# A change to a kernel

A Trainium2 kernel in raw Bass. Each change is traced through the code before it is run; then its result is given, and at the end why.

## The inputs

The reference program's inputs, by name, type and shape:

~~~text
x: float32 [2048, 128]
adj: float32 [2048, 2048]
L0_gnn_W_proj: float32 [128, 128]
L0_gnn_b_proj: float32 [128]
L0_gnn_W_gcn: float32 [128, 128]
L0_gnn_b_gcn: float32 [128]
L0_ffn_Wg: float32 [128, 8]
L0_ffn_bg: float32 [8]
L0_ffn_bias: float32 [8]
L0_ffn_W1: float32 [8, 128, 256]
L0_ffn_b1: float32 [8, 256]
L0_ffn_W2: float32 [8, 256, 128]
L0_ffn_b2: float32 [8, 128]
L1_gnn_w: float32 [128, 128]
L1_ffn_ln1_w: float32 [128]
L1_ffn_ln2_w: float32 [128]
L1_ffn_wq: float32 [128, 128]
L1_ffn_wk: float32 [64, 128]
L1_ffn_wv: float32 [64, 128]
L1_ffn_wo: float32 [128, 128]
L1_ffn_router_w: float32 [8, 128]
L1_ffn_w1: float32 [8, 341, 128]
L1_ffn_w2: float32 [8, 128, 341]
L1_ffn_w3: float32 [8, 341, 128]
~~~

## The kernel

This version passes the check below. Parts that the changes do not touch are left out, as marked.

~~~python
from contextlib import ExitStack
import concourse.bass as bass
from concourse import mybir
F32 = mybir.dt.float32
F16 = mybir.dt.float16
BF16 = mybir.dt.bfloat16
I32 = mybir.dt.int32
ALU = mybir.AluOpType
ACT = mybir.ActivationFunctionType
AX_X = mybir.AxisListType.X
P = 128
T = 2048
D = 128
NT = T // P
CW = 512
NC = T // CW
TPC = CW // P
# ... lines 18 to 29 left out
NKV = 2
HD = 32
SX = 32.0
SW = 256.0
SH = 8.0
SQ = 8.0
STAGE = 99
class Chain:
    def __init__(self, eng, sem):
        self.eng, self.sem, self.done, self.here = eng, sem, 0, 0
# ... lines 40 to 44 left out
    def turn(self, i, per):
# ... lines 46 to 55 left out
def program(nc, x_in, adj_t, adj_in, w_proj, b_proj, w_gcn, b_gcn, f0_wg, f0_bg, f0_bias, f0_w1, f0_b1,
            f0_w2, f0_b2, g1_w, ln1, ln2, wq, wk, wv, wo, w_router, f1_w1, f1_w2, f1_w3, cos_t, sin_t, out):
    with ExitStack() as ctx:
# ... lines 59 to 62 left out
        A = sb("A", [P, NT, T])
# ... lines 64 to 66 left out
        R = sb("R", [P, 5 * T])
        xT = sb("xT", [P, T])
        ident = sb("ident", [P, P])
# ... lines 70 to 73 left out
        wmat = sb("wmat", [P, 3, P])
# ... lines 75 to 79 left out
        bst = sb("bst", [P, NT, 6])
# ... lines 81 to 84 left out
        dis = sb("dis", [P, NT])
# ... lines 86 to 120 left out
        hagg = R[:, 0:2 * CW].rearrange("p (b t) -> p b t", b=2)
        zs = R[:, 2 * CW:4 * CW].rearrange("p (b t) -> p b t", b=2)
        ez = R[:, 4 * CW:6 * CW].rearrange("p (b t) -> p b t", b=2)
        frow = R[:, 6 * CW:8 * CW].rearrange("p (b t) -> p b t", b=2)
        cos_sb = R[:, 2 * T:3 * T]
        sin_sb = R[:, 3 * T:4 * T]
# ... lines 127 to 130 left out
        WQ, WQR, WK, WKR, WV, WR = 0, 128, 256, 320, 384, 448
        o += 456
        A16 = A[:, :, :].bitcast(F16)
        KQ = 3 * HD
        def slot(c, j, n=1):
            return A[:, j:j + n, CW * c:CW * c + CW]
# ... lines 137 to 142 left out
        def values(t, kv):
            o = CW * (t // TPC) + NKV * HD * (t % TPC) + HD * kv
            return A[:, 3, o:o + HD]
        def q16(c, part):
            return half(c, 4, part)
        def k16(c, part):
            return half(c, 5, part)[0:NKV * HD]
        rope = slot(0, 6, 6)
        yT = slot(1, 6, 4)
        o_sb, d_sb, r_sb = (A[:, j, CW:2 * CW] for j in (10, 11, 12))
        Pb = slot(3, 6, 8).rearrange("p (b h) t -> p b h t", b=2)
        o = 3 * CW
        pm = A[:, 15, o:o + NH * TPC * NC].rearrange("p (h q b) -> p h q b", h=NH, q=TPC)
        o += NH * TPC * NC
        m32 = A[:, 15, o:o + 16].rearrange("p (h q) -> p h q", h=NH)
        m16 = A[:, 15, o + 16:o + 24].bitcast(F16).rearrange("p (h q) -> p h q", h=NH)
        o = 4 * T + 848
        ident_b = R[:, o:o + 64].bitcast(BF16)
        ident_h = R[:, o + 64:o + 128].bitcast(F16)
        mask_ts = R[:, o + 128:o + 192].bitcast(BF16)
        mask_st = R[:, o + 192:o + 256].bitcast(BF16)
        v13 = A[:, 6:10, 2 * CW:2 * CW + H1].rearrange("p (s m) h -> p s m h", s=2)
        v2 = A[:, 10:12, 2 * CW:2 * CW + 3 * D].rearrange("p s (k d) -> p s k d", k=3)
# ... lines 166 to 179 left out
        th, tl = xT16[:, 0:T], xT16[:, T:2 * T]
        ps = ctx.enter_context(nc.psum_tensor("ps", [P, 8, CW], F32))
# ... lines 182 to 247 left out
        s_hagg = sem("gnn1_aggregate_copied")
        s_z = sem("gnn1_product")
        s_zn = sem("gnn1_negative_part")
        s_ez = sem("gnn1_exp_ready")
        s_x3 = sem("gnn1_added")
        s_attw = sem("attention_weights_loaded")
        s_attws = sem("attention_weights_split")
        s_hn = sem("attention_rows_ready")
        s_qp = sem("query_product")
        s_kp = sem("key_product")
        s_vp = sem("value_product")
        s_qr = sem("query_rotated")
        s_kr = sem("key_rotated")
        s_qhi = sem("query_high_ready")
        s_khi = sem("key_high_ready")
        s_V = sem("values_ready")
        s_qlo = sem("query_low_ready")
        s_klo = sem("key_low_ready")
        s_mc = sem("masks_made")
        s_stack = [sem(f"queries_keys_stacked_chunk{i}") for i in range(NC)]
        s_rm = sem("row_max_bank_filled")
        s_rmf = sem("row_max_bank_read")
# ... lines 270 to 280 left out
        s_thi = sem("layer1_high_ready")
# ... lines 282 to 298 left out
        def first_step(c, j):
            return j == TPC * c + TPC - 1
        def last_step(c, j):
            return j == (TPC * c - 1 if c else 0)
        def max_units(c):
            return [("max", t, h, b) for t in range(TPC * c, TPC * c + TPC) for h in range(NH) for b in range(c + 1)]
# ... lines 305 to 311 stand in the diff
        unit_no = {}
        for what in max_units(0) + neg_units(0):
            unit_no[what] = len(unit_no)
# ... lines 315 to 329 stand in the diff
                        unit_no[what] = len(unit_no)
        for name in ("out", "tr", "logit"):
            unit_no[(name, NC - 1)] = len(unit_no)
        TAIL_BANK = 7
        EARLY, LATE = slice(0, NT - TPC), slice(NT - TPC, NT)
# ... lines 335 to 341 stand in the diff
        small = [
            (wmat[:, 2, :], g1_w), (cols[:, 1:2], b_gcn), (cols[:, 2:3], ln1), (cols[:, 3:4], ln2),
            (wg32[:, :], f0_wg), (gbias[:, 0, :], f0_bg.partition_broadcast(P)),
            (gbias[:, 1, :], f0_bias.partition_broadcast(P)), (b2_sb[:, :], f0_b2),
# ... lines 346 to 349 left out
        def pick(chain, dve, n, L, lg):
# ... lines 351 to 358 left out
            if n == 0:
                chain(dve.scalar_tensor_tensor(out=lg[:, 5], in0=hot, scalar=NEG, in1=L, op0=ALU.mult, op1=ALU.add))
        def combine_weights(chain, eng, w1, w2, lg):
            bc = lambda v: v.unsqueeze(2).broadcast_to([P, NT, 8])
            chain(eng.tensor_tensor(lg[:, 6], lg[:, 3], bc(w1), ALU.mult))
# ... lines 364 to 366 left out
        def _(sp):
# ... lines 368 to 370 left out
            for j in range(NT):
                sp.dma_start(A[:, j, :], adj_t[j]).then_inc(s_A[j], 16)
# ... lines 373 to 392 left out
            if STAGE >= 3:
                sp.wait_ge(s_add0, E0 * NC + 2)
                for dst, src in ((cos_sb, cos_t), (sin_sb, sin_t)):
                    for h in range(NH):
                        sp.dma_start(dst[HD * h:HD * h + HD, :], src).then_inc(s_attw, 16)
                for dst, src in ((wq32, wq), (wk32, wk), (wv32, wv), (wo32, wo), (wr32, w_router)):
                    sp.dma_start(dst, src).then_inc(s_attw, 16)
# ... lines 400 to 406 left out
            if STAGE >= 4:
                for c in range(NC):
                    for done, src, dst, heads, order in ((s_qlo, q16, queries, NH, (0, 1, 0)), (s_klo, k16, keys, NKV, (0, 0, 1))):
                        sp.wait_ge(done, c + 1)
# ... lines 411 to 425 left out
            else:
# ... lines 427 to 430 left out
                else:
                    sp.wait_ge(s_x3, NC)
# ... lines 433 to 435 left out
        def _(pool):
# ... lines 437 to 455 left out
            for j in range(1, NT):
                pool.wait_ge(s_A[j], 16)
                pool.tensor_tensor(asum, A[:, 0, :] if j == 1 else asum, A[:, j, :], ALU.add).then_inc(s_asum, 1)
# ... lines 459 to 470 left out
            def split_expert0(s, count, free):
# ... lines 472 to 479 left out
                pool.tensor_tensor(w1l[:, s], st_w1[:, s], w1h[:, s], ALU.subtract).then_inc(s_w1s, 1)
                chain(times(flat0(w2h, s), flat0(st_w2, s), 1))
                pool.tensor_tensor(w2l[:, s], st_w2[:, s], w2h[:, s], ALU.subtract).then_inc(s_w2, 1)
# ... lines 483 to 490 left out
            pool.tensor_tensor(dis[:, :], sm[:, 11, :], neg_half[:, :], ALU.pow).then_inc(s_dis, 1)
# ... lines 492 to 501 left out
            pool.tensor_copy(ident_h[:, :], ident[:, :]).then_inc(s_mc, 1)
            pool.wait_ge(s_mc, 1)
            for g in range(NC):
# ... lines 505 to 507 left out
                pool.tensor_tensor(rd[:, w], rstd[:, w], dis[:, w], ALU.mult).then_inc(s_rstd, 1)
            if STAGE < 4:
                return
            for g in range(NC):
# ... lines 512 to 522 left out
                last.then_inc(s_mc, 1)
                pool.wait_ge(s_mc, g + 2)
            pool.memset(v2[:, :, 2, :], 0.0).then_inc(s_tail, 1)
            chain(pool.tensor_scalar(factor[:, 3:4], cols[:, 3:4], SW, None, ALU.mult))
            def split_expert1(s, count, free):
# ... lines 528 to 533 left out
                pool.tensor_tensor(v13l[:, s], v13[:, s], v13h[:, s], ALU.subtract).then_inc(s_w13, 1)
                chain(times(flat0(v2h, s), flat0(v2, s), 1))
                pool.tensor_tensor(v2l[:, s], v2[:, s], v2h[:, s], ALU.subtract).then_inc(s_w22, 1)
# ... lines 537 to 549 left out
        def _(act):
            for dst, src in first:
                act.dma_start(dst, src).then_inc(s_first, 16)
            for dst, src in small:
                act.dma_start(dst, src).then_inc(s_small, 16)
# ... lines 555 to 561 left out
            def features(done):
                for g in range(NC):
                    act.activation(xT[:, CW * g:CW * g + CW], ps[:, g, :], ACT.Relu, bias=cols[:, 1:2]).then_inc(done, 1)
# ... lines 565 to 567 left out
            with many_entries(act):
                with act.Fori(0, NT) as i:
                    act.wait_ge(g_sq, i + 1)
                    act.activation(f_row, f_row, ACT.Tanh).then_inc(g_tanh, 1)
                    for q in range(4):
                        act.wait_ge(g_tr, 4 * i + q + 1)
                        act.wait_ge(g_mm, 4 * i + q + 1)
                        act.activation(rT[:, q % 2, :], ps[:, 6 + q % 2, :], ACT.Copy).then_inc(g_cp, 1)
                act.wait_ge(g_mm, 4 * NT + 2)
                features(g_feat)
            def high_parts(n):
                g = n % NC
                act.wait_ge(s_tr, NC + n + 1)
                act.activation(xh[:, CW * g:CW * g + CW], ps[:, n % 2 + 6, :], ACT.Copy, scale=SX).then_inc(s_xhi, 1)
# ... lines 582 to 586 left out
            def relu(i, gg, k):
# ... lines 588 to 591 left out
                act.activation(h32[:, u % 4, :], ps[:, H_BANKS[u % 4], :], ACT.Relu, bias=b1[:, s, k:k + 1],
                               scale=1.0 / (SX * SW))
                act.activation(hh_hi[:, gg % 4, k, :], ps[:, H_BANKS[u % 4], :], ACT.Relu, bias=b1s[:, s, k:k + 1],
                               scale=SH / (SX * SW)).then_inc(s_relu, 1)
            def bias2_copy(half):
                act.wait_ge(s_cT, half + 1)
                act.activation(combT[:, 2 * CW * half:2 * CW * half + 2 * CW], ps[0:8, 4:6, :], ACT.Copy).then_inc(s_cTc, 1)
# ... lines 599 to 613 left out
            if STAGE < 3:
                return
            def aggregate_copy(c):
                act.wait_ge(s_agg1, c + 1)
                if c >= 2:
                    act.wait_ge(s_z, c - 1)
                act.activation(hagg[:, c % 2, :], ps[:, c % 2, :], ACT.Copy).then_inc(s_hagg, 1)
            def elu_exp(c):
                act.wait_ge(s_zn, c + 1)
                act.activation(ez[:, c % 2, :], ez[:, c % 2, :], ACT.Exp).then_inc(s_ez, 1)
            def high1(c):
                act.wait_ge(s_tr1, c + 1)
                act.activation(th[:, CW * c:CW * c + CW], ps[:, 3, :], ACT.Copy, scale=SX).then_inc(s_thi, 1)
            def high_queries(c):
                act.wait_ge(s_qr, c + 1)
                act.activation(q16(c, 0), rope[:, 2, :], ACT.Copy).then_inc(s_qhi, 1)
            def values_and_high_keys(c):
# ... lines 631 to 636 stand in the diff
                for c in range(NC):
                    aggregate_copy(c)
                    elu_exp(c)
# ... lines 640 to 656 stand in the diff
            def router_exp(n, w):
                act.wait_ge(s_route, n * ROUTE_STEPS + 2)
                act.activation(lg1[:, 2, w], lg1[:, 1, w], ACT.Exp).then_inc(s_re, 1)
            for n, (c, j) in enumerate(steps):
                t0 = max(0, P * (j - TPC * c))
                for pair in range(2):
                    act.wait_ge(s_st, 2 * n + pair + 1)
                    if n >= 2:
                        act.wait_ge(s_pv, n - 1)
                    act.activation(Pb[:, n % 2, 2 * pair:2 * pair + 2, t0:CW], ps[:, 2 * pair:2 * pair + 2, t0:CW], ACT.Exp,
                                   scale=1.0 / (SQ * SQ * float(HD) ** 0.5)).then_inc(s_p, 1)
# ... lines 668 to 673 stand in the diff
                    act.wait_ge(s_pv, n + 1)
                    act.activation(o_sb, ps[:, 6, :], ACT.Copy)
                    act.activation(d_sb, ps[:, 7, :], ACT.Copy).then_inc(s_od, 1)
            act.sem_inc(s_silu, 3)
            def silu(i, u):
# ... lines 679 to 682 left out
                act.activation(silu_sb[0:r, k, :], ps[0:r, k, :], ACT.Silu, scale=1.0 / (SX * SW)).then_inc(s_silu, 1)
            def high_hidden(i, u):
# ... lines 685 to 688 left out
                act.activation(g_hi(gg % 4, k)[0:r], g32[0:r, u % 6, :], ACT.Copy).then_inc(s_ghi, 1)
# ... lines 690 to 703 left out
        def _(pe):
# ... lines 705 to 713 left out
            for g in range(NC):
                pe.wait_ge(s_pre_ev, g + 1)
                pe.matmul(ps[:, 4 + g, :], wmat[:, 0, :], xT[:, CW * g:CW * g + CW], start=True, stop=True).then_inc(s_h2p, 1)
# ... lines 717 to 736 left out
            pe.transpose(ps[0:1, 6, 0:P], cnt[:, 0:1], ident[:, :]).then_inc(s_cmT, 1)
# ... lines 738 to 849 left out
            if STAGE < 3:
                return
            def aggregate(c):
                if c == 0:
                    pe.wait_ge(s_xn, 3 * NC)
                if c >= 2:
                    pe.wait_ge(s_hagg, c - 1)
                for j in range(NT):
                    if STAGE >= 4:
                        if c >= 2 and j == 0:
# ... lines 860 to 867 stand in the diff
                        q = j % TPC
                        pe.matmul(ps[:, c % 2, P * q:P * q + P], G[:, j, :], ident[:, :], start=(j == 0), stop=False,
                                  skip_group_check=True)
                    last = pe.matmul(ps[:, c % 2, :], G[:, j, :], A[:, j, CW * c:CW * c + CW],
                                     start=(j == 0 and c > 0), stop=(j == NT - 1), skip_group_check=True)
                last.then_inc(s_agg1, 1)
            def times_w(c):
                pe.wait_ge(s_hagg, c + 1)
                if c:
                    pe.wait_ge(s_x3, c)
                for q in range(TPC):
                    last = pe.matmul(ps[:, 2, P * q:P * q + P], hagg[:, c % 2, P * q:P * q + P], wmat[:, 2, :],
                                     start=True, stop=True)
                last.then_inc(s_z, 1)
            def transposed_rows(c):
                pe.wait_ge(s_hn, c + 1)
                if c:
                    pe.wait_ge(s_V, c)
                for q in range(TPC):
                    last = pe.transpose(ps[:, 3, P * q:P * q + P], frow[:, c % 2, P * q:P * q + P], ident[:, :])
                last.then_inc(s_tr1, 1)
            def product3(dst, w0, w1, g):
                for n, (b, a) in enumerate(((0, th), (0, tl), (1, th))):
                    last = pe.matmul(dst, watt[:, b, w0:w1], a[:, CW * g:CW * g + CW], start=(n == 0), stop=(n == 2))
                return last
            def query_products(c):
                if c == 0:
                    pe.wait_ge(s_attws, 1)
                else:
                    pe.wait_ge(s_kr, c)
# ... lines 898 to 918 stand in the diff
                    pe.wait_ge(s_rmf, n if bank == TAIL_BANK else n - 1)
                if what[0] == "max":
                    _, t, h, b = what
                    if (t % TPC, h, b) == (0, 0, 0):
# ... lines 923 to 928 stand in the diff
                    last = pe.matmul(ps[:, bank, 0:width], queries(t // TPC, h)[0:KQ, P * (t % TPC):P * (t % TPC) + P],
                                     keys(b, h // (NH // NKV))[0:KQ, 0:width], start=not diagonal, stop=True,
                                     skip_group_check=True)
                elif what[0] == "neg":
                    _, c, h = what
                    pe.wait_ge(s_m, c + 1)
                    for q in range(TPC):
                        last = pe.matmul(ps[KQ:KQ + 1, bank, P * q:P * q + P], m16[:, h, q:q + 1], ident_h[:, :],
                                         start=True, stop=True)
                elif what[0] == "out":
                    c = what[1]
                    pe.wait_ge(s_yT, c + 1)
                    for q in range(TPC):
                        last = pe.matmul(ps[:, bank, P * q:P * q + P], yT[:, c, P * q:P * q + P], wo32, start=True, stop=True)
                elif what[0] == "tr":
                    c = what[1]
# ... lines 945 to 950 stand in the diff
                    for q in range(TPC):
                        t = TPC * c + q
                        for m, (a, b) in enumerate(((th, 0), (tl, 0), (th, 1))):
# ... lines 954 to 959 stand in the diff
                k = j - TPC * c
# ... lines 961 to 966 stand in the diff
                    pe.matmul(ps[:, h, t0:t0 + P], ident_b[:, :], mask_st[:, :], start=True, stop=False,
                              skip_group_check=True)
                last = pe.matmul(ps[:, h, t0:CW], keys(j // TPC, h // (NH // NKV))[0:KQ + 1, P * (j % TPC):P * (j % TPC) + P],
                                 queries(c, h)[0:KQ + 1, t0:CW], start=k < 0, stop=True, skip_group_check=True)
                if h % 2:
                    last.then_inc(s_st, 1)
            def weigh(n, bank, heads):
# ... lines 974 to 979 stand in the diff
                    kv = h // (NH // NKV)
                    w = values(j, kv) if bank == 6 else ones[:, :]
                    last = pe.matmul(ps[HD * h:HD * h + HD, bank, t0:CW], w, Pb[:, n % 2, h, t0:CW],
# ... lines 983 to 1003 stand in the diff
                todo = [what for what in units_at[step] if filled_by_pe(what)]
                ends = last_step(*step) and n + 1 < len(steps)
                parts = [4, 5, 6, 7, 0, 1, 2, 3] if ends else list(range(8))
                among = 4 if ends else 8
                done = 0
                for turn, part in enumerate(parts):
                    upto = min(len(todo), -(-len(todo) * (turn + 1) // among))
                    for what in todo[done:upto]:
                        unit(what)
                    done = upto
                    if part >= NH:
                        weigh(n, 6 + (part - NH) // 2, (0, 1) if part % 2 == 0 else (2, 3))
                    elif n + 1 < len(steps):
# ... lines 1017 to 1044 left out
            pe.wait_ge(s_rmf, unit_no[("logit", NC - 2)] + 1)
# ... lines 1046 to 1052 left out
            pe.wait_ge(s_rmf, unit_no[("logit", NC - 1)] + 1)
# ... lines 1054 to 1063 left out
        def _(dve):
# ... lines 1065 to 1067 left out
            def statistics(g, src):
                for t in range(TPC * g, TPC * g + TPC):
                    last = dve.bn_stats(bst[:, t, :], src[:, t, :])
                chain(last)
                for t in range(TPC * g, TPC * g + TPC):
                    last = dve.bn_aggr(mv[:, t, :], bst[:, t, :])
                chain(last)
                dve.tensor_scalar(ve[:, TPC * g:TPC * g + TPC], mv[:, TPC * g:TPC * g + TPC, 1], EPS_LN, None,
                                  ALU.add).then_inc(s_var, 1)
# ... lines 1077 to 1148 left out
            for g in range(NC):
                dve.wait_ge(s_ftr, g + 1)
                dve.tensor_tensor(x[:, TPC * g:TPC * g + TPC, :].rearrange("p a d -> p (a d)"), ps[:, 6 + g % 2, :],
                                  x[:, TPC * g:TPC * g + TPC, :].rearrange("p a d -> p (a d)"), ALU.add).then_inc(s_x1, 1)
# ... lines 1153 to 1161 left out
            def low_parts(n):
                g = n % NC
                dve.wait_ge(s_xhi, n + 1)
                dve.scalar_tensor_tensor(out=xl[:, CW * g:CW * g + CW], in0=ps[:, n % 2 + 6, :], scalar=SX,
                                         in1=xh[:, CW * g:CW * g + CW], op0=ALU.mult, op1=ALU.subtract).then_inc(s_xlo, 1)
# ... lines 1167 to 1170 left out
            split(wg16[:, 0, :], wg16[:, 1, :], wg32[:, :], SW).then_inc(s_wg, 1)
# ... lines 1172 to 1176 left out
            split(w1h[:, 0], w1l[:, 0], st_w1[:, 0], SW).then_inc(s_w00, 1)
            split(w2h[:, 0], w2l[:, 0], st_w2[:, 0], SW).then_inc(s_w00, 1)
            dve.wait_ge(s_gate, 1)
            chain(dve.tensor_tensor(lg[:, 8, 0, :], gbias[:, 0, :], gbias[:, 1, :], ALU.add))
            dve.scalar_tensor_tensor(out=lg[:, 0], in0=ps[:, 4, 0:8 * NT].rearrange("p (t e) -> p t e", e=8),
                                     scalar=1.0 / (SX * SW), in1=lg[:, 8, 0, :].unsqueeze(1).broadcast_to([P, NT, 8]),
                                     op0=ALU.mult, op1=ALU.add).then_inc(s_logit, 1)
# ... lines 1184 to 1188 left out
            def low(i, gg):
                for k in range(K0):
# ... lines 1191 to 1193 left out
                    dve.scalar_tensor_tensor(out=hh_lo[:, gg % 4, k, :], in0=h32[:, u % 4, :], scalar=SH,
                                             in1=hh_hi[:, gg % 4, k, :], op0=ALU.mult, op1=ALU.subtract).then_inc(s_hlo, 1)
# ... lines 1196 to 1200 left out
            def add(i, gg):
# ... lines 1202 to 1214 left out
            def turn(i, first, last):
                for gg in range(2 * NC):
                    low(i, gg)
                    if first and gg == 0:
                        pick(chain, dve, 1, lg[:, 5], lg)
                        dve.tensor_tensor(sm[:, 2], sm[:, 1], sm[:, 0], ALU.subtract).then_inc(s_diff, 1)
                    if first and gg == 1:
# ... lines 1222 to 1228 left out
                        dve.tensor_scalar(sm[:, 11, :], ps[:, 5, 0:NT], 1.0, None, ALU.add).then_inc(s_degv, 1)
# ... lines 1230 to 1235 left out
                    if first and gg in (6, 7):
# ... lines 1237 to 1240 left out
                        dve.tensor_tensor(x[:, w, :].rearrange("p t d -> p (t d)"), ps[:, 4:6, :].rearrange("p c t -> p (c t)"),
                                          x[:, w, :].rearrange("p t d -> p (t d)"), ALU.add).then_inc(s_b2a, 1)
# ... lines 1243 to 1249 left out
            turn(E0 // 2 - 1, False, True)
            for gg in (2 * NC - 2, 2 * NC - 1):
                add(E0 // 2 - 1, gg)
                statistics_of_gnn1(gg - NC)
            if STAGE < 3:
                return
            for g in range(NC):
                dve.wait_ge(s_rstd, 2 * NC + g + 1)
                for t in range(TPC * g, TPC * g + TPC):
                    last = dve.tensor_scalar(G[:, t, :], x[:, t, :], mv[:, t, 0:1], rd[:, t:t + 1], ALU.subtract, ALU.mult)
                last.then_inc(s_xn, 1)
            if STAGE >= 4:
                dve.wait_ge(s_attw, 16 * (2 * NH + 5))
                for src, ln, a, b in ((wq32, 2, WQ, WQR), (wk32, 2, WK, WKR), (wv32, 2, WV, WR), (wr32, 3, WR, WR + 8)):
                    chain(dve.tensor_scalar(src, src, cols[:, ln:ln + 1], SW, ALU.mult, ALU.mult))
                    chain(split(watt[:, 0, a:b], watt[:, 1, a:b], src, 1.0))
                for part in range(2):
                    for a, b, n in ((WQ, WQR, NH), (WK, WKR, NKV)):
                        w = HD * n
                        src = watt[:, part, a:a + w].rearrange("p (h s d) -> p h s d", h=n, s=2)
                        dst = watt[:, part, b:b + w].rearrange("p (h s d) -> p h s d", h=n, s=2)
# ... lines 1271 to 1283 stand in the diff
                dve.scalar_tensor_tensor(out=rows(x, c), in0=ez[:, c % 2, :], scalar=-1.0, in1=rows(x, c), op0=ALU.add,
                                         op1=ALU.add).then_inc(s_x3, 1)
            if STAGE < 4:
                for c in range(NC):
                    elu(c)
            if STAGE < 4:
                return
            def elu_and_statistics(c):
                elu(c)
                dve.wait_ge(s_x3, c + 1)
                statistics(c, x)
            def layer1_rows(c):
                normalise(3 * NC + c + 1, c, x, xn)
                if c >= 2:
                    dve.wait_ge(s_tr1, c - 1)
                for q in range(TPC):
                    t = TPC * c + q
                    last = dve.tensor_scalar(frow[:, c % 2, P * q:P * q + P], x[:, t, :], mv[:, t, 0:1], rd[:, t:t + 1],
                                             ALU.subtract, ALU.mult)
                last.then_inc(s_hn, 1)
            def low1(c):
                dve.wait_ge(s_thi, c + 1)
                dve.scalar_tensor_tensor(out=tl[:, CW * c:CW * c + CW], in0=ps[:, 3, :], scalar=SX,
                                         in1=th[:, CW * c:CW * c + CW], op0=ALU.mult, op1=ALU.subtract).then_inc(s_tlo, 1)
            def rotate(c, parts, b0, ready, done, high_done, low_done, dst):
                dve.wait_ge(ready, c + 1)
                for n, table in enumerate((cos_sb, sin_sb)):
                    last = dve.scalar_tensor_tensor(out=rope[0:parts, b0 + n, :], in0=ps[0:parts, 6 + n, :],
                                                    scalar=SQ / (SX * SW), in1=table[0:parts, CW * c:CW * c + CW],
                                                    op0=ALU.mult, op1=ALU.mult)
                chain(last)
                dve.tensor_tensor(rope[0:parts, b0 + 2, :], rope[0:parts, b0, :], rope[0:parts, b0 + 1, :],
                                  ALU.add).then_inc(done, 1)
                dve.wait_ge(high_done, c + 1)
                dve.tensor_tensor(dst(c, 1), rope[0:parts, b0 + 2, :], dst(c, 0), ALU.subtract).then_inc(low_done, 1)
                dve.wait_ge(low_done, c + 1)
            def rotate_queries(c):
# ... lines 1321 to 1334 stand in the diff
                at = n * ROUTE_STEPS + step
                logits, exps, eq, key = lg1[:, 0, w], lg1[:, 2, w], lg1[:, 1, w], lg1[:, 8, w]
                hot = (lg1[:, 3, w], lg1[:, 4, w])
                rest = lg1[:, 5, w]
# ... lines 1339 to 1342 left out
                if step == 0:
                    dve.wait_ge(s_rmf, unit_no[("logit", (w.stop - 1) // TPC)] + 1)
                    i = dve.reduce_max(a, logits, AX_X)
                elif step == 1:
                    i = dve.tensor_tensor(eq, logits, bc(a), ALU.subtract)
                elif step == 2:
                    dve.wait_ge(s_re, n + 1)
                    i = dve.reduce_sum(a, exps, AX_X)
                elif step == 3:
                    i = dve.reciprocal(b, a)
                elif step == 4:
                    i = dve.tensor_tensor(logits, exps, bc(b), ALU.mult)
                elif step in (5, 11):
# ... lines 1356 to 1377 left out
            def unit(what):
                if filled_by_pe(what):
                    n, bank = unit_no[what], unit_bank(what)
                    dve.wait_ge(s_rm, n + 1)
                if what[0] == "max":
                    _, t, h, b = what
                    width = P * (t % TPC + 1) if b == t // TPC else CW
                    dve.reduce_max(pm[:, h, t % TPC, b:b + 1], ps[:, bank, 0:width], AX_X).then_inc(s_rmf, 1)
                    c = t // TPC
                    if what == max_units(c)[-1]:
                        dve.wait_ge(s_rmf, n + 1)
# ... lines 1389 to 1391 left out
                elif what[0] == "neg":
                    _, c, h = what
                    dve.tensor_copy(queries(c, h)[KQ:KQ + 1], ps[KQ:KQ + 1, bank, :]).then_inc(s_rmf, 1)
                elif what[0] == "out":
                    c = what[1]
                    w = slice(TPC * c, TPC * c + TPC)
                    dve.tensor_tensor(rows(xn, c), ps[:, bank, :], rows(xn, c), ALU.add).then_inc(s_rmf, 1)
                    dve.wait_ge(s_rmf, n + 1)
# ... lines 1400 to 1406 left out
                    dve.scalar_tensor_tensor(out=ve[:, w], in0=ve[:, w], scalar=EPS_RMS, in1=mv[:, w, 1], op0=ALU.add,
                                             op1=ALU.add).then_inc(s_ms, 1)
                elif what[0] == "rows":
# ... lines 1410 to 1413 left out
                    last.then_inc(s_fn, 1)
                    dve.tensor_tensor(rows(x, c), rows(x, c), rows(xn, c), ALU.add).then_inc(s_x4, 1)
                elif what[0] == "tr":
                    c = what[1]
# ... lines 1418 to 1423 stand in the diff
                                      1.0 / (SX * SW), None, ALU.mult).then_inc(s_rmf, 1)
                elif what == ("choose", 0):
                    for step in (0, 1):
                        route(step, EARLY, 0)
                elif what == ("choose", 2):
                    for step in range(2, ROUTE_STEPS):
                        route(step, EARLY, 0)
            def normalised(c, part):
                w = slice(P * part, P * part + P)
                if part < TPC:
                    if part == 0:
                        dve.wait_ge(s_od, c + 1)
                    dve.reciprocal(r_sb[:, w], d_sb[:, w]).then_inc(s_rec, 1)
                else:
# ... lines 1438 to 1455 stand in the diff
                    while part <= TPC and what[0] == "out":
                        normalised(c - 1, part)
                        part += 1
                    unit(what)
# ... lines 1460 to 1469 left out
            def hidden(i, u):
# ... lines 1471 to 1475 left out
                dve.scalar_tensor_tensor(out=g32[0:r, u % 6, :], in0=ps[0:r, 3 + k, :], scalar=SH / (SX * SW),
                                         in1=silu_sb[0:r, k, :], op0=ALU.mult, op1=ALU.mult).then_inc(s_hh, 1)
            def low_hidden(i, u):
# ... lines 1479 to 1481 left out
                dve.tensor_tensor(g_lo(gg % 4, k)[0:r], g32[0:r, u % 6, :], g_hi(gg % 4, k)[0:r],
                                  ALU.subtract).then_inc(s_glo, 1)
# ... lines 1484 to 1559 left out
~~~

## The check

Each version is built for the chip and then run in the instruction-level simulator with its race detector on. The run must end, and the outputs must be finite and agree with the reference within bounds. A version can fail by a data race, a semaphore race, a deadlock, NaN or inf, wrong values, a read of memory that it has not written, or a refusal by the build. The simulator fills memory that was never written with NaN and refuses most reads of bytes that still belong to an earlier tile. The race detector takes semaphore waits and drains, with what follows from them, as order. Queue order serves between TensorE's matmuls and transposes, except in the row-tile case below; on another engine it does not order a compute instruction's write after an earlier compute instruction's read, whatever the distance. It also counts as data races, when nothing orders them, two engines on one PSUM bank and 32-partition quadrant, reads included; two matmuls from different row tiles of one tiling mode into one bank and quadrant; and two Pool instructions in which different Q7 cores both read or both write the same 16 partitions, the cores being counted from each operand's start partition. A wait on an engine's compute instruction covers its earlier compute instructions. Most reads of SBUF or PSUM bytes last written under another tensor's name are refused, padding included.

## Change 1, to the kernel above

~~~diff
--- before.py
+++ after.py
@@ -305,7 +305,15 @@
         def neg_units(c):
             return [("neg", c, h) for h in range(NH)]
         def filled_by_pe(what):
-            return what[0] in ("max", "neg", "out", "tr", "logit")
+            return what[0] in ("max", "neg", "out", "tr", "logit", "w", "t", "qa", "qb", "ka", "kb", "v")
+        before = {(0, 0): [("w", 3)],
+                  (0, 1): [("v", 2), ("qa", 2), ("qb", 2), ("qsum", 2)],
+                  (0, 2): [("qlow", 2), ("ka", 2), ("kb", 2), ("ksum", 2)],
+                  (0, 3): [("klow", 2)],
+                  (1, 0): [("qa", 3), ("qb", 3), ("qsum", 3)],
+                  (1, 1): [("qlow", 3), ("ka", 3), ("kb", 3), ("ksum", 3)],
+                  (1, 2): [("klow", 3), ("v", 3)]}
+        behind = {(0, 0): [("elu", 3), ("t", 2)], (0, 1): [("stat", 3)], (0, 2): [("rows1", 3)], (0, 3): [("t", 3)]}
         after = {2: ("out",), 3: ("rows",), 4: ("tr",), 6: ("logit",)}
         choose = {8: ("choose", 0), 9: ("choose", 1), 10: ("choose", 2)}
         units_at = {}
@@ -315,15 +323,17 @@
         for c in range(NC):
             own = [step for step in steps if step[0] == c]
             todo = max_units(c + 1) if c + 1 < NC else []
-            per_step = -(-len(todo) // (len(own) - 1))
+            late = 1 if c == 1 else 0
+            per_step = -(-len(todo) // (len(own) - 1 - late))
             for turn, step in enumerate(own):
-                units = todo[turn * per_step:(turn + 1) * per_step]
+                units = todo[(turn - late) * per_step:(turn + 1 - late) * per_step] if turn >= late else []
                 if turn == len(own) - 1 and todo:
                     units = neg_units(c + 1)
                 if c and turn in after:
                     units = units + [after[turn] + (c - 1,)]
                 if c == NC - 1 and turn in choose:
                     units = units + [choose[turn]]
+                units = before.get((c, turn), []) + units + behind.get((c, turn), [])
                 units_at[step] = units
                 for what in units:
                     if filled_by_pe(what):
@@ -335,7 +345,6 @@
         def unit_bank(what):
             return TAIL_BANK if what[0] in ("out", "tr", "logit") and what[1] == NC - 1 else 4 + unit_no[what] % 2
         H_BANKS = (0, 1, 6, 7)
-        EARLY_UNITS = 8
         ROUTE_STEPS = 23
         block = ctx.enter_context(nc.Block())
         first = [(wmat[:, 0, :], w_proj), (wmat[:, 1, :], w_gcn), (cols[:, 0:1], b_proj)]
@@ -631,6 +640,8 @@
                 act.wait_ge(s_vp, c + 1)
                 act.activation(A[:, 3, CW * c:CW * c + TPC * NKV * HD], ps[:, 3, 0:TPC * NKV * HD],
                                ACT.Copy, scale=1.0 / (SX * SW)).then_inc(s_V, 1)
+                high_keys(c)
+            def high_keys(c):
                 act.wait_ge(s_kr, c + 1)
                 act.activation(k16(c, 0), rope[0:NKV * HD, 5, :], ACT.Copy).then_inc(s_khi, 1)
             if STAGE < 4:
@@ -640,17 +651,18 @@
             if STAGE < 4:
                 return
             aggregate_copy(0)
-            for c in range(1, NC + 1):
-                if c >= 2:
-                    high_queries(c - 2)
-                elu_exp(c - 1)
-                if c >= 2:
-                    values_and_high_keys(c - 2)
-                high1(c - 1)
-                if c < NC:
-                    aggregate_copy(c)
-            high_queries(NC - 1)
-            values_and_high_keys(NC - 1)
+            elu_exp(0)
+            high1(0)
+            aggregate_copy(1)
+            high_queries(0)
+            elu_exp(1)
+            values_and_high_keys(0)
+            high1(1)
+            aggregate_copy(2)
+            high_queries(1)
+            elu_exp(2)
+            values_and_high_keys(1)
+            aggregate_copy(3)
             def high_of_rows(c):
                 act.wait_ge(s_rm, unit_no[("tr", c)] + 1)
                 act.activation(th[:, CW * c:CW * c + CW], ps[:, unit_bank(("tr", c)), :], ACT.Copy, scale=SX).then_inc(s_thi, 1)
@@ -668,6 +680,16 @@
                 for what in units_at[(c, j)]:
                     if what[0] == "tr":
                         high_of_rows(what[1])
+                    if what[0] == "t":
+                        act.wait_ge(s_rm, unit_no[what] + 1)
+                        act.activation(th[:, CW * what[1]:CW * what[1] + CW], ps[:, unit_bank(what), :], ACT.Copy,
+                                       scale=SX).then_inc(s_thi, 1)
+                    if what[0] == "elu":
+                        elu_exp(what[1])
+                    if what[0] == "qsum":
+                        high_queries(what[1])
+                    if what[0] == "ksum":
+                        high_keys(what[1])
                     if what == ("choose", 1):
                         router_exp(0, EARLY)
                 if last_step(c, j):
@@ -860,8 +882,11 @@
                             query_products(c - 2)
                         if c >= 2 and j == 4:
                             key_value_products(c - 2)
-                        if c >= 1 and j == 13:
+                        if c in (1, 2) and j == 13:
                             transposed_rows(c - 1)
+                        if c == NC - 1 and j >= 6:
+                            for what in early[2 * (j - 6):2 * (j - 5)]:
+                                unit(what)
                     if c >= 1 and j == 2:
                         times_w(c - 1)
                     if j // TPC == c:
@@ -898,21 +923,21 @@
                 pe.wait_ge(s_tlo, c + 1)
                 product3(ps[:, 6, :], WQ, WQR, c)
                 product3(ps[:, 7, :], WQR, WK, c).then_inc(s_qp, 1)
-            def key_value_products(c):
+            def value_products(bank, c):
                 for q in range(TPC):
                     t = TPC * c + q
                     for n, (a, b) in enumerate(((th, 0), (tl, 0), (th, 1))):
-                        last = pe.matmul(ps[:, 3, NKV * HD * q:NKV * HD * (q + 1)], a[:, P * t:P * t + P],
+                        last = pe.matmul(bank[:, NKV * HD * q:NKV * HD * (q + 1)], a[:, P * t:P * t + P],
                                          watt[:, b, WV:WR], start=(n == 0), stop=(n == 2))
-                last.then_inc(s_vp, 1)
+                return last
+            COLUMNS = {"qa": (WQ, WQR), "qb": (WQR, WK), "ka": (WK, WKR), "kb": (WKR, WV)}
+            def key_value_products(c):
+                value_products(ps[:, 3, :], c).then_inc(s_vp, 1)
                 pe.wait_ge(s_qr, c + 1)
                 product3(ps[0:NKV * HD, 6, :], WK, WKR, c)
                 product3(ps[0:NKV * HD, 7, :], WKR, WV, c).then_inc(s_kp, 1)
-            for c in range(NC):
-                aggregate(c)
-            if STAGE < 4:
-                times_w(NC - 1)
-                return
+            early = max_units(0) + neg_units(0)
+            assert len(early) == 20
             def unit(what):
                 n, bank = unit_no[what], unit_bank(what)
                 if n >= 2:
@@ -923,6 +948,7 @@
                         pe.wait_ge(s_stack[t // TPC], 16 * 3 * (NH + NKV))
                     diagonal = b == t // TPC
                     width = P * (t % TPC + 1) if diagonal else CW
+                    pe.wait_ge(s_mc, 1)
                     if diagonal:
                         pe.matmul(ps[:, bank, width - P:width], ident_b[:, :], mask_ts[:, :], start=True, stop=False,
                                   skip_group_check=True)
@@ -945,6 +971,26 @@
                     pe.wait_ge(s_fn, c + 1)
                     for q in range(TPC):
                         last = pe.transpose(ps[:, bank, P * q:P * q + P], G[:, TPC * c + q, :], ident[:, :])
+                elif what[0] == "w":
+                    c = what[1]
+                    pe.wait_ge(s_hagg, c + 1)
+                    for q in range(TPC):
+                        last = pe.matmul(ps[:, bank, P * q:P * q + P], hagg[:, c % 2, P * q:P * q + P], wmat[:, 2, :],
+                                         start=True, stop=True)
+                elif what[0] == "t":
+                    c = what[1]
+                    pe.wait_ge(s_hn, c + 1)
+                    for q in range(TPC):
+                        last = pe.transpose(ps[:, bank, P * q:P * q + P], frow[:, c % 2, P * q:P * q + P], ident[:, :])
+                elif what[0] in COLUMNS:
+                    c = what[1]
+                    pe.wait_ge(s_rmf, unit_no[("t", c)] + 1)
+                    w0, w1 = COLUMNS[what[0]]
+                    last = product3(ps[0:w1 - w0, bank, :], w0, w1, c)
+                elif what[0] == "v":
+                    c = what[1]
+                    pe.wait_ge(s_rmf, unit_no[("t", c)] + 1)
+                    last = value_products(ps[:, bank, :], c)
                 else:
                     c = what[1]
                     pe.wait_ge(s_rmf, unit_no[("tr", c)] + 1)
@@ -954,6 +1000,11 @@
                             last = pe.matmul(ps[:, bank, 8 * q:8 * q + 8], a[:, P * t:P * t + P], watt[:, b, WR:WR + 8],
                                              start=(m == 0), stop=(m == 2))
                 last.then_inc(s_rm, 1)
+            for c in range(NC):
+                aggregate(c)
+            if STAGE < 4:
+                times_w(NC - 1)
+                return
             def scores(n, h):
                 pair = h // 2
                 c, j = steps[n]
@@ -961,6 +1012,7 @@
                 t0 = max(0, P * k)
                 if first_step(c, j):
                     pe.wait_ge(s_rmf, unit_no[("neg", c, NH - 1)] + 1)
+                    pe.wait_ge(s_mc, c + 2)
                 if n and h % 2 == 0:
                     pe.wait_ge(s_p, 2 * (n - 1) + pair + 1)
                 if k >= 0:
@@ -974,6 +1026,8 @@
                 c, j = steps[n]
                 t0 = max(0, P * (j - TPC * c))
                 pe.wait_ge(s_p, 2 * n + 2)
+                if first_step(c, j) and c >= 2:
+                    pe.wait_ge(s_rmf, unit_no[("v", c)] + 1)
                 if first_step(c, j) and c:
                     pe.wait_ge(s_od, c)
                 for h in heads:
@@ -983,21 +1037,11 @@
                                      start=first_step(c, j), stop=last_step(c, j), skip_group_check=True)
                 if bank == 7 and h == NH - 1:
                     last.then_inc(s_pv, 1)
-            pe.wait_ge(s_mc, 1)
-            early = max_units(0) + neg_units(0)
-            query_products(NC - 2)
-            times_w(NC - 1)
-            for what in early[0:EARLY_UNITS]:
-                unit(what)
-            key_value_products(NC - 2)
-            transposed_rows(NC - 1)
-            for what in early[EARLY_UNITS:]:
-                unit(what)
-            query_products(NC - 1)
-            key_value_products(NC - 1)
-            pe.wait_ge(s_kr, NC)
-            pe.wait_ge(s_V, NC)
-            pe.wait_ge(s_mc, NC + 1)
+            pe.wait_ge(s_hagg, NC)
+            pe.wait_ge(s_x3, NC - 1)
+            pe.wait_ge(s_V, 2)
+            pe.wait_ge(s_kr, 2)
+            pe.wait_ge(s_mc, 3)
             for h in range(NH):
                 scores(0, h)
             for n, step in enumerate(steps):
@@ -1271,13 +1315,16 @@
                         dve.tensor_scalar(dst[:, :, 0, :], src[:, :, 1, :], -1.0, None, ALU.mult)
                         last = dve.tensor_copy(dst[:, :, 1, :], src[:, :, 0, :])
                 last.then_inc(s_attws, 1)
-            def elu(c):
-                dve.wait_ge(s_z, c + 1)
+            def scaled_product(c, bank):
                 for q in range(TPC):
                     t = TPC * c + q
-                    last = dve.tensor_scalar(zs[:, c % 2, P * q:P * q + P], ps[:, 2, P * q:P * q + P], dis[:, t:t + 1],
+                    last = dve.tensor_scalar(zs[:, c % 2, P * q:P * q + P], ps[:, bank, P * q:P * q + P], dis[:, t:t + 1],
                                              None, ALU.mult)
-                chain(last)
+                return last
+            def elu(c, scaled=False):
+                if not scaled:
+                    dve.wait_ge(s_z, c + 1)
+                    chain(scaled_product(c, 2))
                 dve.tensor_scalar(ez[:, c % 2, :], zs[:, c % 2, :], 0.0, None, ALU.min).then_inc(s_zn, 1)
                 chain(dve.scalar_tensor_tensor(out=rows(x, c), in0=zs[:, c % 2, :], scalar=0.0, in1=rows(x, c), op0=ALU.max, op1=ALU.add))
                 dve.wait_ge(s_ez, c + 1)
@@ -1321,14 +1368,6 @@
                 rotate(c, P, 0, s_qp, s_qr, s_qhi, s_qlo, q16)
             def rotate_keys(c):
                 rotate(c, NKV * HD, 3, s_kp, s_kr, s_khi, s_klo, k16)
-            for c in range(NC - 1):
-                if c:
-                    rotate_queries(c - 1)
-                elu_and_statistics(c)
-                if c:
-                    rotate_keys(c - 1)
-                layer1_rows(c)
-                low1(c)
             def route(step, w, n):
                 W = w.stop - w.start
                 bc = lambda v: v.unsqueeze(2).broadcast_to([P, W, 8])
@@ -1418,6 +1457,45 @@
                     dve.wait_ge(s_thi, NC + c + 1)
                     dve.scalar_tensor_tensor(out=tl[:, CW * c:CW * c + CW], in0=ps[:, bank, :], scalar=SX,
                                              in1=th[:, CW * c:CW * c + CW], op0=ALU.mult, op1=ALU.subtract).then_inc(s_rmf, 1)
+                elif what[0] == "w":
+                    scaled_product(what[1], bank).then_inc(s_rmf, 1)
+                    dve.wait_ge(s_rmf, n + 1)
+                elif what[0] == "elu":
+                    elu(what[1], scaled=True)
+                elif what[0] == "stat":
+                    dve.wait_ge(s_x3, what[1] + 1)
+                    statistics(what[1], x)
+                elif what[0] == "rows1":
+                    layer1_rows(what[1])
+                elif what[0] == "t":
+                    c = what[1]
+                    dve.wait_ge(s_thi, c + 1)
+                    dve.scalar_tensor_tensor(out=tl[:, CW * c:CW * c + CW], in0=ps[:, bank, :], scalar=SX,
+                                             in1=th[:, CW * c:CW * c + CW], op0=ALU.mult, op1=ALU.subtract).then_inc(s_rmf, 1)
+                elif what[0] in ("qa", "qb", "ka", "kb"):
+                    c = what[1]
+                    parts, b0 = (P, 0) if what[0][0] == "q" else (NKV * HD, 3)
+                    swapped = what[0][1] == "b"
+                    table = sin_sb if swapped else cos_sb
+                    dve.scalar_tensor_tensor(out=rope[0:parts, b0 + swapped, :], in0=ps[0:parts, bank, :],
+                                             scalar=SQ / (SX * SW), in1=table[0:parts, CW * c:CW * c + CW],
+                                             op0=ALU.mult, op1=ALU.mult).then_inc(s_rmf, 1)
+                elif what[0] in ("qsum", "ksum"):
+                    parts, b0, done = (P, 0, s_qr) if what[0][0] == "q" else (NKV * HD, 3, s_kr)
+                    dve.wait_ge(s_rmf, unit_no[(what[0][0] + "b", what[1])] + 1)
+                    dve.tensor_tensor(rope[0:parts, b0 + 2, :], rope[0:parts, b0, :], rope[0:parts, b0 + 1, :],
+                                      ALU.add).then_inc(done, 1)
+                elif what[0] in ("qlow", "klow"):
+                    c = what[1]
+                    parts, b0, high_done, low_done, dst = ((P, 0, s_qhi, s_qlo, q16) if what[0][0] == "q" else
+                                                           (NKV * HD, 3, s_khi, s_klo, k16))
+                    dve.wait_ge(high_done, c + 1)
+                    dve.tensor_tensor(dst(c, 1), rope[0:parts, b0 + 2, :], dst(c, 0), ALU.subtract).then_inc(low_done, 1)
+                    dve.wait_ge(low_done, c + 1)
+                elif what[0] == "v":
+                    c = what[1]
+                    dve.tensor_scalar(A[:, 3, CW * c:CW * c + TPC * NKV * HD], ps[:, bank, 0:TPC * NKV * HD],
+                                      1.0 / (SX * SW), None, ALU.mult).then_inc(s_rmf, 1)
                 elif what[0] == "logit":
                     c = what[1]
                     dve.tensor_scalar(lg1[:, 0, TPC * c:TPC * c + TPC], ps[:, bank, 0:8 * TPC].rearrange("p (t e) -> p t e", e=8),
@@ -1438,18 +1516,20 @@
                     dve.wait_ge(s_rec, TPC * (c + 1))
                     dve.tensor_tensor(yT[:, c, :], o_sb, r_sb, ALU.mult).then_inc(s_yT, 1)
                     dve.wait_ge(s_yT, c + 1)
-            early = max_units(0) + neg_units(0)
-            rotate_queries(NC - 2)
-            elu_and_statistics(NC - 1)
-            for what in early[0:EARLY_UNITS]:
+            elu_and_statistics(0)
+            layer1_rows(0)
+            low1(0)
+            rotate_queries(0)
+            elu_and_statistics(1)
+            rotate_keys(0)
+            layer1_rows(1)
+            low1(1)
+            rotate_queries(1)
+            elu_and_statistics(2)
+            rotate_keys(1)
+            for what in max_units(0) + neg_units(0):
                 unit(what)
-            rotate_keys(NC - 2)
-            layer1_rows(NC - 1)
-            low1(NC - 1)
-            for what in early[EARLY_UNITS:]:
-                unit(what)
-            rotate_queries(NC - 1)
-            rotate_keys(NC - 1)
+            layer1_rows(2)
             part = TPC + 1
             for n, (c, j) in enumerate(steps):
                 for what in units_at[(c, j)]:
~~~

### Trace

1. Hunks in diff order.
- Unit tables: new PE-filled kinds w, t, qa, qb, ka, kb, v, placed by `before` and `behind`; `late` shifts chunk 1's max units. Banks 4 and 5, `s_rm`, `s_rmf`.
- `EARLY_UNITS` removed.
- ACT: `high_keys` split out; the pipeline is unrolled and ends with `aggregate_copy(3)`; per-step "t", "elu", "qsum", "ksum" added.
- PE `aggregate`: `transposed_rows` only for c in (1, 2); in c == 3, from j = 6, two early units per j.
- PE products: `value_products` takes a bank. `unit` moves above the aggregate loop and gains a wait on `s_mc` and new branches.
- `scores` waits `s_mc >= c + 2`; `weigh` waits for ("v", c); the start waits change.
- DVE: `scaled_product`, `elu(scaled)`, new unit branches, unrolled start.

2. Unit numbering. `max_units(0)` is 4 rows x 4 heads x 1 block = 16 and `neg_units(0)` is 4, so the assertion of 20 holds. Chunk 0's steps have 32 max units, ceil(32/3) = 11 per step: 11, 11, 10, then neg. Chunk 1 has 48 over 8 - 1 - 1 = 6 turns, 8 each in turns 1 to 6, then neg at turn 7. Chunk 2 has 64 at 6 per step over 11 turns. No unit is dropped. Step (0, 0) becomes w3 (no. 20), 11 max (21 to 31), elu 3, t2 (32).

3. Does each PE-filled unit raise `s_rmf` once on DVE? "w", "t", "qa".."kb" and "v" each end in one `.then_inc(s_rmf, 1)`; "qsum", "qlow", "elu", "stat" and "rows1" raise other semaphores and are not in `filled_by_pe`. The count n + 1 therefore stays matched to unit n.

4. Do the split counters `s_thi` and `s_tr1` still line up? `high1(0)`, `high1(1)`, t2 and t3 give `s_thi` 1 to 4; the first `high_of_rows` comes in chunk 1, as increment 5, which is what `dve.wait_ge(s_thi, NC + c + 1)` expects. `transposed_rows` runs for 0 and 1, so `s_tr1` reaches 2; `layer1_rows(2)` waits for 1 and `layer1_rows(3)` for 2. These match, and each frees the right `frow` half.

5. Is there a cycle at step (0, 0)? PE's t2 waits `s_hn >= 3`, raised by `layer1_rows(2)`, which DVE runs before the steps. w3 waits `s_hagg >= 4`, raised by `aggregate_copy(3)` once `s_agg1` is 4. ACT's exp of step 0 needs `s_st` from `scores(0, h)`, issued before the loop. `elu(3, scaled=True)` raises `s_zn` before ACT's `elu_exp(3)` is needed. ACT's "t" waits only for PE's `s_rm`. No cycle shows in these lines; the body of `normalise` and the Pool masks loop are left out.

6. The early units now run inside `aggregate(3)`. PE at j = 6 issues units 0 and 1 before `pe.matmul(ps[:, c % 2, :], G[:, j, :], A[:, j, CW * c:CW * c + CW]`. At j = 7 come 2 and 3, at j = 10 units 8 and 9, at j = 13 units 14 and 15, at j = 14 units 16 and 17, at j = 15 units 18 and 19, followed by the matmul for j = 15. The aggregate accumulates in bank 1 (c % 2) and the units in banks 4 and 5, so their zero regions are apart; the Trainium skill puts the `first_mm` clear at one 2 KiB bank times the written quadrants. That closes the PSUM side.

7. What does DVE write while these units run? For each max unit it does `dve.reduce_max(pm[:, h, t % TPC, b:b + 1], ps[:, bank, 0:width], AX_X)`. The location of `pm` is unchanged: `o = 3 * CW`, `pm = A[:, 15, o:o + NH * TPC * NC]`, that is A[:, 15, 1536:1600]. Next come `m32` at A[:, 15, 1600:1616] and `m16` in A[:, 15, 1616:1624].
The PE matmul at c = 3, j = 15 reads `A[:, 15, 1536:2048]`. Those bytes are adjacency data loaded by `sp.dma_start(A[:, j, :], adj_t[j])`, and they cover all of `pm`, `m32` and `m16`. Are they read before being overwritten?

8. Test of the order. DVE's unit n waits only `s_rm >= n + 1`, which PE raises as unit n ends; no DVE line printed there waits for `s_agg1 >= 4` or `s_hagg >= 4`. PE's unit n waits `s_rmf >= n - 1` for n >= 2. At j = 14 the neg units 16 and 17 also wait `s_m >= 1`, which belongs to the maxima being ready in `m16`. At j = 15 units 18 and 19 wait `s_rmf >= 17` and `>= 18`. Units 0 to 15, the sixteen `reduce_max` writes, have then all completed, and only after that does PE issue the j = 15 matmul. The overwrite therefore precedes the read on every schedule. Before the change, all early units came after the whole `for c in range(NC): aggregate(c)` loop, so j = 15 had already been consumed.

9. Is this a data race instead? The `pm` writes raise `s_rmf`, and PE waits for 17 or more before the read, so write and read are ordered by semaphore. The neg units consume `m16` after `s_m`, which puts the `m16` write ahead of PE's read too; the lines that write `m32` and `m16` are left out, but the `m16` matmul operand needs them complete. The next `pm` writes, for chunk 1, follow a wait on `s_rm` for units issued after `aggregate(3)`. Nothing printed leaves this pair unordered, so the detector has no complaint about it. The tensor name is A throughout, so the foreign-bytes check does not apply.

10. What comes out? For b = 0 the sixteen words at offsets 16h + 4q of `pm` hold row maxima of raw scores in place of adjacency entries of source block 15 for target nodes 1536 + 16h + 4q. `m32` replaces 16 more columns, and `m16` replaces 8 columns with pairs of fp16 patterns read as fp32. With 128 partitions summed, hagg for those nodes of chunk 3 is wrong by a large amount. It passes through w3, `elu`, and the residual `rows(x, 3)` into the output.

11. Could it show as inf rather than a finite error? Two fp16 patterns read as one fp32 can be very large in magnitude. Taking an fp16 near -640 as 0xE100, the fp32 lies near 2^67, and squares in `statistics` could approach the fp32 limit. The scale of the inputs and of `m16` is not printed, so this is possible, not certain. The `pm` columns alone are moderate in size and certainly wrong.

12. Remaining places, briefly. "v" is written by DVE to A[:, 3, ...], and `weigh` waits for ("v", c) for c >= 2; for c of 0 and 1 the start waits `s_V >= 2`. `scores` waits `s_mc >= c + 2`, weaker than the old single wait for 5 but per chunk; the Pool lines that would confirm it are left out. `tl` is ordered by `s_rmf` of ("t", c), and `th` by the DVE wait on `s_thi` before that increment. No earlier failure shows.

13. Weighing: the clobber of A[:, 15, 1536:1624] before the last adjacency tile of `aggregate(3)` is certain on every schedule and fully ordered by semaphores. The run should end without a race report and disagree with the reference for nodes of the last chunk. Overflow to inf is the next possibility. The forecast is wrong values.

Verdict before the run: it gives wrong values (chance of passing: 4 in 100).

### Result

The version produced NaN or inf.

~~~text
NonfiniteError: bst has 16 nonfinite elements, 2.083333333333333%
~~~

## Trying a fix

Steps 7 to 11 found it. One `bn_stats` record has 128 x 6 = 768 elements, and 16 are 2.083%: likely two per partition for the 8 nodes 1616 to 1623 that `m16` replaces. Tile 15 must be consumed before unit 0; swapping it with tile 5 moves no buffer.

~~~diff
--- before.py
+++ after.py
@@ -890,9 +890,10 @@
                     if c >= 1 and j == 2:
                         times_w(c - 1)
-                    if j // TPC == c:
-                        q = j % TPC
-                        pe.matmul(ps[:, c % 2, P * q:P * q + P], G[:, j, :], ident[:, :], start=(j == 0), stop=False,
+                    i = {5: NT - 1, NT - 1: 5}.get(j, j) if c == NC - 1 else j
+                    if i // TPC == c:
+                        q = i % TPC
+                        pe.matmul(ps[:, c % 2, P * q:P * q + P], G[:, i, :], ident[:, :], start=(j == 0), stop=False,
                                   skip_group_check=True)
-                    last = pe.matmul(ps[:, c % 2, :], G[:, j, :], A[:, j, CW * c:CW * c + CW],
+                    last = pe.matmul(ps[:, c % 2, :], G[:, i, :], A[:, i, CW * c:CW * c + CW],
                                      start=(j == 0 and c > 0), stop=(j == NT - 1), skip_group_check=True)
                 last.then_inc(s_agg1, 1)
~~~

In chunk 3 tile 15 is now read at j = 5, before unit 0 is issued, so DVE's wait on `s_rm` orders every write of `pm`, `m32` and `m16` after that read. Start and stop still follow j, and each tile and identity term is added once. The changed order of summation only alters rounding. The main risk is a second fault in the new attention units or the left-out Pool and SP lines. Chance of passing: 77 in 100.

The patched version passed the check.

The run confirms that the nonfinite values went away with the overwrite; it does not show by which columns they came, and the patched version was not run on a chip. The patch cures the fault. It adds no wait and keeps every early unit at its j, giving up only the plain order of summation. "Tile 15 must be consumed before unit 0" holds while the scratch and the units stay where they are. By the printed lines a swap with any j from 1 to 4 would serve as well, though none was run.

## Why change 1 failed

The deciding rule comes from the code: scratch laid over a tile may be filled only after the last read of those columns. A semaphore order that puts the write first makes the wrong value certain and leaves the race detector nothing to report. In the passing kernel, finishing all of `for c in range(NC): aggregate(c)` before the early units protected these lines. A chip would be harmed: it would read the same ordered, wrong bytes.

The trace in hindsight. Steps 7 and 8 found the real cause; step 11 went wrong in its arithmetic and step 13 ranked by it. Step 11 put a sample pattern `0xE100` near 2^67 and then wrote that squares in `statistics` "could approach the fp32 limit". The square is near 2^134, above the limit of about 2^128. In the reinterpretation, the fp16 exponent and its top three mantissa bits become the fp32 exponent, so any finite upper half of magnitude 512 or more gives at least 2^65, whose square overflows.

The scores carry the factor `SQ` twice, 64 in all, which makes maxima of that size plausible, though the lines that fill `m16` are left out. `elu` keeps positive values through `op0=ALU.max`, and `statistics(what[1], x)` is the first printed place after it that would square them. Following one spoiled column that far would have put inf above finite error, though the input scale is not printed.

To carry over. When scratch laid over a dead tile is filled earlier than before, check that the last reader of those columns still comes first. If the clobbering data is of a narrower dtype, carry the reinterpreted magnitude through the next squaring before choosing between wrong values and inf.
